# SBUF layout of the routing scratch: the region shared by the hot-expert transposes, the packed cold buffer and the cold-tile bookkeeping

A Trainium2 kernel in raw Bass, reviewed for correctness before it was run.

## The reference

~~~python
import numpy as np
import jax
import jax.numpy as jnp
def _softmax(x, axis=-1):
    return jax.nn.softmax(x, axis=axis)
def _gelu(x):
    return jax.nn.gelu(x, approximate=True)
def _silu(x):
    return jax.nn.silu(x)
def _sigmoid(x):
    return jax.nn.sigmoid(x)
def _layernorm(x, axis=-1, eps=1e-05):
    m = jnp.mean(x, axis=axis, keepdims=True)
    v = jnp.var(x, axis=axis, keepdims=True)
    return (x - m) / jnp.sqrt(v + eps)
def _scatter_add(tgt, idx, src, axis=0):
    return tgt.at[idx].add(src)
def _segment_sum(src, seg, n):
    return jax.ops.segment_sum(src, seg, n)
kernel_name = 'mk_gnn_ffn_d1_gnn_r64_720781'
def setup_inputs(seed: int=0):
    np.random.seed(seed)
    _w = jnp.asarray
    def _rec_inputs():
        import jax
        import jax.numpy as jnp
        _gk = jax.random.key(seed)
        x = -0.0003929 + 0.9999 * jax.random.normal(jax.random.fold_in(_gk, 1), (256, 1024), jnp.float32)
        src = jax.random.randint(jax.random.fold_in(_gk, 2), (8192,), 0, 256, jnp.int32)
        dst = jnp.minimum((256 * jax.random.uniform(jax.random.fold_in(_gk, 3), (8192,)) ** 2.0).astype(jnp.int32), 16383)
        _o = jnp.argsort(dst, stable=True)
        src = src[_o]
        dst = dst[_o]
        return (x, src, dst)
    x, src, dst = _rec_inputs()
    def _L0_gnn_setup():
        import jax, jax.numpy as jnp
        import numpy as np
        NH, NO = (64, 192)
        N = NH + NO
        E_HH, E_OO, E_HO = (128, 640, 256)
        E = E_HH + E_OO + E_HO
        D = 1024
        key = jax.random.key(seed)
        ks = jax.random.split(key, 12)
        w = lambda k, s: jax.random.normal(k, s, jnp.float32) * 0.02
        return {'n_f': jax.random.normal(ks[0], (N, D), jnp.float32), 'W_hh': w(ks[1], (2 * D, D)), 'b_hh': jnp.zeros((D,), jnp.float32), 'W_oo': w(ks[2], (2 * D, D)), 'b_oo': jnp.zeros((D,), jnp.float32), 'W_ho': w(ks[3], (2 * D, D)), 'b_ho': jnp.zeros((D,), jnp.float32), 'W_a': w(ks[4], (D, 1)), 'b_a': jnp.zeros((1,), jnp.float32), 'W_hn': w(ks[5], (2 * D, D)), 'b_hn': jnp.zeros((D,), jnp.float32), 'W_on': w(ks[6], (2 * D, D)), 'b_on': jnp.zeros((D,), jnp.float32), 'edge_src': jax.random.randint(ks[7], (E,), 0, N, jnp.int32), 'edge_dst': jax.random.randint(ks[8], (E,), 0, N, jnp.int32)}
    _L0_gnn_all = _L0_gnn_setup()
    _L0_gnn_in = {k: v for k, v in _L0_gnn_all.items() if k in ('W_hh', 'b_hh', 'W_oo', 'b_oo', 'W_ho', 'b_ho', 'W_a', 'b_a', 'W_hn', 'b_hn', 'W_on', 'b_on')}
    del _L0_gnn_all
    def _L0_ffn_setup():
        import jax, jax.numpy as jnp
        import numpy as np
        TOP_K = 4
        key = jax.random.key(seed)
        ks = jax.random.split(key, 5)
        B, T, D = (2, 1024, 1024)
        P, PD = (256, 32)
        return {'x': jax.random.normal(ks[0], (B, T, D), dtype=jnp.float32), 'hasher_w': jax.random.normal(ks[1], (PD, D), dtype=jnp.float32) * 0.03, 'keys': jax.random.normal(ks[2], (P, PD), dtype=jnp.float32) * 0.1, 'values_down': jax.random.normal(ks[3], (P, D, PD), dtype=jnp.float32) * 0.01, 'values_up': jax.random.normal(ks[4], (P, PD, D), dtype=jnp.float32) * 0.01, 'scale': jnp.full((1,), 0.1, dtype=jnp.float32)}
    _L0_ffn_all = _L0_ffn_setup()
    _L0_ffn_in = {k: v for k, v in _L0_ffn_all.items() if k in ('hasher_w', 'keys', 'values_down', 'values_up', 'scale')}
    del _L0_ffn_all
    return {'x': x, 'src': src, 'dst': dst, 'L0_gnn_W_hh': _L0_gnn_in['W_hh'], 'L0_gnn_b_hh': _L0_gnn_in['b_hh'], 'L0_gnn_W_oo': _L0_gnn_in['W_oo'], 'L0_gnn_b_oo': _L0_gnn_in['b_oo'], 'L0_gnn_W_ho': _L0_gnn_in['W_ho'], 'L0_gnn_b_ho': _L0_gnn_in['b_ho'], 'L0_gnn_W_a': _L0_gnn_in['W_a'], 'L0_gnn_b_a': _L0_gnn_in['b_a'], 'L0_gnn_W_hn': _L0_gnn_in['W_hn'], 'L0_gnn_b_hn': _L0_gnn_in['b_hn'], 'L0_gnn_W_on': _L0_gnn_in['W_on'], 'L0_gnn_b_on': _L0_gnn_in['b_on'], 'L0_ffn_hasher_w': _L0_ffn_in['hasher_w'], 'L0_ffn_keys': _L0_ffn_in['keys'], 'L0_ffn_values_down': _L0_ffn_in['values_down'], 'L0_ffn_values_up': _L0_ffn_in['values_up'], 'L0_ffn_scale': _L0_ffn_in['scale']}
def reference(x, src, dst, L0_gnn_W_hh, L0_gnn_b_hh, L0_gnn_W_oo, L0_gnn_b_oo, L0_gnn_W_ho, L0_gnn_b_ho, L0_gnn_W_a, L0_gnn_b_a, L0_gnn_W_hn, L0_gnn_b_hn, L0_gnn_W_on, L0_gnn_b_on, L0_ffn_hasher_w, L0_ffn_keys, L0_ffn_values_down, L0_ffn_values_up, L0_ffn_scale):
    import jax
    import jax.numpy as jnp
    def _L0_gnn_ref(n_f, W_hh, b_hh, W_oo, b_oo, W_ho, b_ho, W_a, b_a, W_hn, b_hn, W_on, b_on, edge_src, edge_dst):
        import jax, jax.numpy as jnp
        import numpy as np
        NH, NO = (64, 192)
        N = NH + NO
        E_HH, E_OO, E_HO = (128, 640, 256)
        E = E_HH + E_OO + E_HO
        D = 1024
        feat = jnp.concatenate([n_f[edge_src], n_f[edge_dst]], axis=1)
        e_hh = jax.nn.relu(feat[:E_HH] @ W_hh + b_hh)
        e_oo = jax.nn.relu(feat[E_HH:E_HH + E_OO] @ W_oo + b_oo)
        e_ho = jax.nn.relu(feat[E_HH + E_OO:] @ W_ho + b_ho)
        e_f = jnp.concatenate([e_hh, e_oo, e_ho], axis=0)
        logit = (e_f @ W_a + b_a)[:, 0]
        m = jax.lax.stop_gradient(jax.ops.segment_max(logit, edge_dst, num_segments=N))
        ex = jnp.exp(logit - m[edge_dst])
        den = jax.ops.segment_sum(ex, edge_dst, num_segments=N)
        alpha = ex / den[edge_dst]
        z_f = jax.ops.segment_sum(alpha[:, None] * n_f[edge_src], edge_dst, num_segments=N)
        nf2 = jnp.concatenate([n_f, z_f], axis=1)
        h_new = jax.nn.relu(nf2[:NH] @ W_hn + b_hn)
        o_new = jax.nn.relu(nf2[NH:] @ W_on + b_on)
        return jnp.concatenate([h_new, o_new], axis=0)
    def _L0_ffn_ref(x, hasher_w, keys, values_down, values_up, scale):
        import jax, jax.numpy as jnp
        import numpy as np
        TOP_K = 4
        h = jnp.einsum('btd,pd->btp', x, hasher_w)
        sim = jnp.einsum('btp,np->btn', h, keys)
        vals, idx = jax.lax.top_k(sim, TOP_K)
        w = jax.nn.softmax(vals, axis=-1)
        out = jnp.zeros_like(x)
        for k in range(TOP_K):
            ik = idx[..., k]
            vd = values_down[ik]
            vu = values_up[ik]
            proj = jax.nn.silu(jnp.einsum('btd,btdp->btp', x, vd))
            o = jnp.einsum('btp,btpd->btd', proj, vu)
            out = out + o * w[..., k:k + 1]
        return x + out * scale
    x = x + _L0_gnn_ref(_layernorm(x, axis=-1), L0_gnn_W_hh, L0_gnn_b_hh, L0_gnn_W_oo, L0_gnn_b_oo, L0_gnn_W_ho, L0_gnn_b_ho, L0_gnn_W_a, L0_gnn_b_a, L0_gnn_W_hn, L0_gnn_b_hn, L0_gnn_W_on, L0_gnn_b_on, src, dst)
    x = x + _L0_ffn_ref(_layernorm(x, axis=-1)[None], L0_ffn_hasher_w, L0_ffn_keys, L0_ffn_values_down, L0_ffn_values_up, L0_ffn_scale)[0]
    return x
_drawn_inputs = setup_inputs
def setup_inputs(seed=0):
    import zlib
    import numpy as np
    out = dict(_drawn_inputs(seed))
    spreads = {'L0_gnn_b_hh': (0.0, 2.0),
     'L0_gnn_b_oo': (0.0, 2.0),
     'L0_gnn_b_ho': (0.0, 2.0),
     'L0_gnn_b_hn': (0.0, 0.1),
     'L0_gnn_b_on': (0.0, 0.1)}
    factors = {'L0_gnn_W_hh': 64.0,
     'L0_gnn_W_oo': 40.526,
     'L0_ffn_hasher_w': 8.0,
     'L0_ffn_keys': 8.0,
     'L0_ffn_values_down': 8.0,
     'L0_ffn_values_up': 8.0}
    for name, (base, spread) in spreads.items():
        noise = np.random.default_rng([zlib.crc32(name.encode()), seed]).standard_normal(out[name].shape)
        drawn = base * np.exp(spread * noise) if base else spread * noise
        out[name] = jnp.asarray(drawn.astype(out[name].dtype))
    for name, factor in factors.items():
        out[name] = (out[name] * factor).astype(out[name].dtype)
    return out
~~~

## The kernel before

This version passed the check below.

Parts that the change does not touch are left out, as marked.

~~~python
from contextlib import ExitStack
import concourse.bass as bass
from concourse import mybir
from concourse.alu_op_type import AluOpType as ALU
F32 = mybir.dt.float32
F32R = mybir.dt.float32r
BF16 = mybir.dt.bfloat16
F16 = mybir.dt.float16
I32 = mybir.dt.int32
U32 = mybir.dt.uint32
ACT = mybir.ActivationFunctionType
RMAX = bass.bass_isa.ReduceOp.max
P = 128
N = 256
NT = N // P
D = 1024
C = D // P
HALF = 512
NH = 64
TURNED = 2 * N
TURNED_OWN = TURNED + P
E = 8192
ET = E // P
HEAD = 6
FIRST_TILE = [0, 1, HEAD]
JT = ET - HEAD
NBK = 16
WN = JT + NBK
MOST = WN - 1
COLS = HEAD + WN
IN_NF = 32
IN_RAW = 16
CHUNK = 4
REGS = 8
EARLY = 3
ROW_SETS = 4
COL_SETS = 6
ROW = 80
CHUNKS = (JT + CHUNK - 1) // CHUNK
STACK_BASE = (0, 64, 128, 192)
STACK_HI = (0, 64, 0, 64)
STACK_BLOCK = (0, 1, 2, 3)
PART = 16
ACT_WINDOWS = 48
PEN = 4
PIECES = 4
POOL_TURN = {28 + n: 14 + 2 * n for n in range(2 * PIECES)}
XP = 256
PD = 32
TOPK = 4
GX = 16
UNIT = 4096
WUNITS = 20
SLOT_W = WUNITS // 2
XT = XP // 2
PER = 12
TWINS = PER // 2
FIXED = GX // 2
HOTS = 3
HOT = HOTS * PER
FIRST_COLD = GX + HOT
COLD = (XP - FIRST_COLD) // PER
PAIRS = (COLD + 1) // 2
SLOTS = 64
PERW = PER * PD
BLK = PERW // P
SMALL = PERW * C
RAWS = 3
BATCHES = (PAIRS + 1) // 2
EPS = 1e-5
NEVER = -3.0e38
BLOCKS = GX * PD // P
def gnn_ffn(nc, x, src, dst, W_hh, b_hh, W_oo, b_oo, W_ho, b_ho, W_a, b_a, W_hn, b_hn, W_on, b_on,
            hasher_w, keys, values_down, values_up, scale, out):
    ctx = ExitStack()
    with ctx:
        def sb(name, shape, dt=F32, where=ctx):
            return where.enter_context(nc.sbuf_tensor(name, shape, dt))
        def sem(name):
            return ctx.enter_context(nc.semaphore(name))
        with ExitStack() as beneath:
            below_first = sb("below_first", [P, SMALL], F32, beneath)
            sum_hi = sb("sum_hi", [P, D], F32R, beneath)[:]
            below_second = sb("below_second", [P, SMALL], F32, beneath)
            sum_lo = sb("sum_lo", [P, D], F32R, beneath)[:]
        raw = sb("raw", [P, 2, UNIT])
        whi = sb("whi", [P, 2, UNIT], F32R)
        wlo = sb("wlo", [P, 2, UNIT], F32R)
        with ExitStack() as beneath:
            ring = sb("ring", [P, 2, 4, P], F32R, beneath)
        with ExitStack() as beneath:
            keep = sb("keep", [P, 5, JT], F32, beneath)
        xt = sb("xt", [P, NT, D])
        wa_b = xt[:, 1, :]
        with ExitStack() as beneath:
            put = sb("put", [P, 2, N], F32R, beneath)
            packed_odd = sb("packed_odd", [P, 2 * BLK * 3 * SLOTS], F32R, beneath)
        nf = sb("nf", [P, NT, D])
        nT = sb("nT", [P, C, TURNED_OWN], F32R)
        iota = sb("iota", [P, N])
        iota16 = sb("iota16", [P, N], F16)
        small = sb("small", [P, 48])
        node, block_pos, rel_neg, spare, row_no, scale_b, ba_b = (
            small[:, a:b] for a, b in ((0, 2), (2, 6), (6, 7), (7, 8), (8, 9), (9, 10), (10, 11)))
        sel_ones = small[0:5, 11:12]
        ident = sb("ident", [P, P])
        ident16 = sb("ident16", [P, P], F16)
        ones16 = sb("ones16", [P, P], F16)
        below16 = sb("below16", [P, P], F16)
        stats = sb("stats", [P, NT, 2, 6])
        mv = sb("mv", [P, NT, 2])
        ln = sb("ln", [P, 5, NT])
        with ExitStack() as ordering:
            pick = sb("pick", [P, NT, COLD, SLOTS], F32R, ordering)
            key_row = sb("key_row", [P, XT], F32, ordering)
            tie_row = sb("tie_row", [P, XT], F32, ordering)
            before16 = sb("before16", [P, XT], F16, ordering)
            at_rank = sb("at_rank", [P, XT], F16, ordering)
            junk = sb("junk", [P, NT * TOPK, XT], BF16, ordering)
            key_col = sb("key_col", [P, 1], F32, ordering)
            rank_col = sb("rank_col", [P, 1], F32, ordering)
            twin_no = sb("twin_no", [P, 1], F16, ordering)
            twin_i = sb("twin_i", [P, NT, 8], I32, ordering)
            twin_f = sb("twin_f", [P, NT, 8], F32, ordering)
            twin16 = sb("twin16", [P, NT, 8], F16, ordering)
            second = sb("second", [P, NT, 8], F32, ordering)
            rank_k = sb("rank_k", [P, NT, TOPK], F32, ordering)
            route_k = sb("route_k", [P, NT, TOPK, GX], F32, ordering)
        sel = sb("sel", [5, 5, P], F32R)
        with ExitStack() as beside:
            win_rows = sb("win_rows", [P, 4, ROW], I32, beside)
        bias_hi = sb("bias_hi", [5, D], F32R)
        bias_lo = sb("bias_lo", [5, D], F32R)
        segmax = sb("segmax", [P, N])
        segall = sb("segall", [P, N])
        logit = sb("logit", [P, COLS])
        peak = sb("peak", [P, COLS])
        ex = sb("ex", [P, COLS])
        ex_16 = sb("ex_16", [P, COLS], F16)
        ex_lo = sb("ex_lo", [P, COLS])
        idx_col = sb("idx_col", [P, 2, ET])
        slot_idx = sb("slot_idx", [P, 2, WN])
        slot_idx16 = sb("slot_idx16", [P, 2, WN], F16)
        bucket_first = sb("bucket_first", [P, NBK])
        with ExitStack() as first:
            ohx = sb("ohx", [P, 2, 8, P], F32R, first)
            idx_b = sb("idx_b", [P, 2, HEAD * P], I32, first)
            chunk_row = sb("chunk_row", [P, ROW_SETS, CHUNK, P], F16, first)
        with ExitStack() as routing:
            sim = sb("sim", [P, NT, XP], F32, routing)
            route = sb("route", [P, NT, XP], F32, routing)
            act_g = sb("act_g", [P, NT, GX * PD], F32, routing)
            gw = sb("gw", [P, NT, GX * PD], F32, routing)
            with ExitStack() as hot:
                gT_hi = sb("gT_hi", [P, 2 * PERW], F32R, hot)
                gT_lo = sb("gT_lo", [P, 2 * PERW], F32R, hot)
            packed_even = sb("packed_even", [P, 2 * BLK * 3 * SLOTS], F32R, routing)
            spare_hot = sb("spare_hot", [P, 4 * PERW - 6 * BLK * SLOTS], F32, routing)
            present = sb("present", [P, 2, NT, COLD], F32, routing)
            present16 = sb("present16", [P, NT, COLD], F16, routing)
            taken = sb("taken", [P, NT, COLD], F32, routing)
        rtmp = sim
        pen = sb("pen", [P, WN, NH], BF16)
        oh_src = sb("oh_src", [P, WN, NH], F16)
        with ExitStack() as early:
            idx_rows = sb("idx_rows", [ET, 2, P], I32, early)
            idx_rowf = sb("idx_rowf", [ET, 2, P], F32, early)
            bias = sb("bias", [5, D], F32, early)
        with ExitStack() as edge:
            tab_src = sb("tab_src", [P, 4, D], F32R, edge)
            with ExitStack() as sorting:
                block2 = sb("block2", [P, 2, JT], F32, sorting)
                bucket = sb("bucket", [P, JT], F32, sorting)
                in_bucket = sb("in_bucket", [P, NBK, JT], F16, sorting)
                count16 = sb("count16", [JT, NBK], F16, sorting)
                earlier = sb("earlier", [JT, NBK, JT], F16, sorting)
                total = sb("total", [P, NBK], F32, sorting)
                total_i = sb("total_i", [P, NBK], I32, sorting)
                windows = sb("windows", [P, 3, NBK], F32, sorting)
                place = sb("place", [P, NBK, JT], F32, sorting)
                slot = sb("slot", [P, JT], F32, sorting)
                slot_i = sb("slot_i", [P, 3, JT], I32, sorting)
            tab_dst = sb("tab_dst", [P, 4, D], F32R, edge)
            with ExitStack() as looped:
                node_tail = sb("node_tail", [P, WN - IN_NF - IN_RAW, P], BF16, looped)
            chunk_gap = sb("chunk_gap", [P, CHUNK, WN], F16, edge)
            part_idx = sb("part_idx", [P, 2, WN], F16, edge)
            head_gap = sb("head_gap", [P, 4, P], F16, edge)
        fold = nf[:, 0, :]
        chunk_col = nf[:].rearrange("p t n -> p (t n)").bitcast(F16)[:, 0:COL_SETS * CHUNK * 2 * WN]\
            .rearrange("p (s j n) -> p s j n", s=COL_SETS, j=CHUNK)
        node_first = nf[:].rearrange("p t n -> p (t n)").bitcast(BF16).rearrange("p (w e) -> p w e", e=P)
        node_last = raw[:, 1, 0:D].bitcast(BF16).rearrange("p (w e) -> p w e", e=P)
        def node_hot(w, count=1):
            kept, at = ((node_first, w) if w < IN_NF else (node_tail, w - IN_NF) if w < WN - IN_RAW
                        else (node_last, w - (WN - IN_RAW)))
            some = kept[:, at:at + count, :]
            return some[:, 0, :] if count == 1 else some
        pen_head = segall
        gap = segall[:].bitcast(F16)
        ex_hi = logit
        win_block = (ex, ex_lo)
        win_row = win_rows[64:65, :, :]
        head_pick = ohx[:, 1, 0:4, :].rearrange("p a e -> p (a e)")
        src_rows = tab_src[:].rearrange("p b n -> p (b n)")
        dst_rows = tab_dst[:].rearrange("p b n -> p (b n)")
        feat_hi = tab_dst[:, 0:2, :].rearrange("p a (c e) -> p (a c) e", e=P)
        feat_lo = tab_dst[:, 2:4, :].rearrange("p a (c e) -> p (a c) e", e=P)
        nf_hi, nf_lo = (wlo[:, 1, NT * D * k:NT * D * (k + 1)].rearrange("p (t n) -> p t n", t=NT) for k in range(2))
        seg_top = bucket_first[0:NH, 0:4]
        seg_part = bucket_first[0:NH, 4:8].bitcast(BF16)[:, 0:4]
        seg_rest = bucket_first[0:NH, 8:12]
        seg_rows = bucket_first[:, 12:16].bitcast(BF16).rearrange("p (b k) -> p b k", k=2)
        ones = sb("ones", [P, P])
        hash_w = sb("hash_w", [PD, D])
        hash2 = sb("hash2", [P, C, 2 * PD], F32R)
        keys_n = sb("keys_n", [P, NT, 2 * PD])
        keysT = sb("keysT", [2 * PD, XP])
        with ExitStack() as late:
            pT = sb("pT", [P, NT, N], F32, late)
            rden = sb("rden", [P, N], F32, late)
            with ExitStack() as pairs:
                head_src = sb("head_src", [P, HEAD, N], F16, pairs)
                head_dst = sb("head_dst", [P, HEAD, 4, 2, NH], F16, pairs)
                oh_dst = sb("oh_dst", [P, WN, 2, NH], F16, pairs)
            junk2 = oh_dst[:, 0:8, :, :].bitcast(BF16).rearrange("p (s k) a n -> p s (k a n)", s=4)
            spread_out = oh_dst[:].rearrange("p w a n -> p (w a n)").bitcast(F32)
            block_peak = spread_out[:, 512:512 + 8 * ROW].rearrange("p (w b) -> p w b", b=8)
            in_block = spread_out[:, 1152:1152 + 4 * ROW].rearrange("p (w b) -> p w b", b=4)
            seg_diag = spread_out[0:NH, 1472:1472 + N].rearrange("p (b n) -> p b n", b=4)
            zT = sb("zT", [P, C, TURNED], F32R, late)
        hT_sb = sb("hT_sb", [2 * PD, N])
        with ExitStack() as static:
            gT_first_hi = sb("gT_first_hi", [P, BLOCKS, N], F32R, static)
            gT_first_lo = sb("gT_first_lo", [P, BLOCKS, N], F32R, static)
            chosen16 = sb("chosen16", [P, NT, TOPK, XT], F16, static)
        cold_even = sb("cold_even", [P, C * 4 * 2 * SLOTS], F32R)
        raw_third = sb("raw_third", [P, SMALL])
        top = sb("top", [P, NT, 8])
        topi = sb("topi", [P, NT, 8], U32)
        topf = sb("topf", [P, NT, 8])
        tope = sb("tope", [P, NT, 8])
        tsum = sb("tsum", [P, NT, 2])
        by_rank = sb("by_rank", [1, XT - FIXED], I32)
        cold_route = sb("cold_route", [P, PAIRS, PER])
        cold_x = [part.rearrange("p (c j a s) -> p c j a s", c=C, j=4, a=2)
                  for part in (cold_even[:], nT[:].rearrange("p c n -> p (c n)")[:, 0:C * 4 * 2 * SLOTS])]
        packed = [g[:].rearrange("p (a b q s) -> p a b q s", a=2, b=BLK, q=3) for g in (packed_even, packed_odd)]
        last_hi, last_lo = (cold_even[:, k * D:(k + 1) * D] for k in range(2))
        before_silu, other_half = act_g[:, 1, 0:PERW], gw[:, 1, 0:PERW]
        rows_hi2, rows_lo2 = ([w[:, t, SMALL:UNIT].rearrange("p (c q) -> p c q", c=C) for t in range(NT)]
                              for w in (whi, wlo))
        ps = ctx.enter_context(nc.psum_tensor("ps", [P, 8 * HALF], F32))
        def bank(b, n=1):
            return ps[:, b * HALF:(b + n) * HALF]
        def pairs_hl(b):
            return bank(4 + b)[0:NH, :].rearrange("p (k a n) -> p k a n", k=4, a=2)
        turned_cn = [[bank(b, 2).rearrange("p (c n) -> p c n", c=C) for b in both] for both in ((0, 2), (6, 2))]
        high_cn = bank(4, 4).rearrange("p (c n) -> p c n", c=C)
        x_loaded = [sem(f"x_loaded{t}") for t in range(NT)]
        idx_loaded = sem("idx_loaded")
        small_loaded = sem("small_loaded")
        edge_loaded = sem("edge_loaded")
        first_batch = sem("first_batch")
        batch_loaded = sem("batch_loaded")
        loaded = [sem(f"loaded{s}") for s in range(2)]
        loaded_late = [sem(f"loaded_late{s}") for s in range(2)]
        hi_ready = [sem(f"hi_ready{s}") for s in range(2)]
        lo_ready = [sem(f"lo_ready{s}") for s in range(2)]
        used = [sem(f"used{s}") for s in range(2)]
        consts = sem("consts")
        pool_chain = sem("pool_chain")
        chain = sem("chain")
        var_ready = sem("var_ready")
        root_ready = sem("root_ready")
        norm_ready = sem("norm_ready")
        nfhi_ready = sem("nfhi_ready")
        nflo_ready = sem("nflo_ready")
        turned = sem("turned")
        turned_hi = sem("turned_hi")
        turned_lo = sem("turned_lo")
        both_ready = sem("both_ready")
        picker_ready = sem("picker_ready")
        feat_done = sem("feat_done")
        feathi_ready = sem("feathi_ready")
        featlo_ready = sem("featlo_ready")
        idx_float = sem("idx_float")
        bucket_ready = sem("bucket_ready")
        counted = sem("counted")
        counts_ready = sem("counts_ready")
        ranked = sem("ranked")
        rank_out = sem("rank_out")
        headdst_pool = sem("headdst_pool")
        headgap_ready = sem("headgap_ready")
        headdst_act = sem("headdst_act")
        sorted_ready = sem("sorted_ready")
        windows_ready = sem("windows_ready")
        pair_column = sem("pair_column")
        row_ready = sem("row_ready")
        far_ready = sem("far_ready")
        srccol_ready = sem("srccol_ready")
        dstcol_ready = sem("dstcol_ready")
        permuted = sem("permuted")
        part_out = sem("part_out")
        decoded = sem("decoded")
        bcast_done = sem("bcast_done")
        win_pen = sem("win_pen")
        win_same = sem("win_same")
        win_src = sem("win_src")
        head_ready = sem("head_ready")
        headsrc_ready = sem("headsrc_ready")
        headdst_ready = sem("headdst_ready")
        smallT = sem("smallT")
        small_ready = sem("small_ready")
        table_done = sem("table_done")
        tabhi_ready = sem("tabhi_ready")
        tablo_ready = sem("tablo_ready")
        onehot_ready = sem("onehot_ready")
        gap_ready = sem("gap_ready")
        gathered = sem("gathered")
        pen_ready = sem("pen_ready")
        dot_done = sem("dot_done")
        seg_done = sem("seg_done")
        hot_kept = sem("hot_kept")
        seg_turned = sem("seg_turned")
        diag_ready = sem("diag_ready")
        seg_spread = sem("seg_spread")
        segrows_ready = sem("segrows_ready")
        blocks_peaked = sem("blocks_peaked")
        nf_again = sem("nf_again")
        first_done = sem("first_done")
        fold_ready = sem("fold_ready")
        peak_done = sem("peak_done")
        diff_ready = sem("diff_ready")
        ex_ready = sem("ex_ready")
        ex_split = sem("ex_split")
        exhi_ready = sem("exhi_ready")
        oh_ready = sem("oh_ready")
        oh_act = sem("oh_act")
        bias_ready = sem("bias_ready")
        x_again = sem("x_again")
        hash_loaded = sem("hash_loaded")
        hash_turned = sem("hash_turned")
        hash_ready = sem("hash_ready")
        paired = sem("paired")
        pT_hi = sem("pT_hi")
        pT_ready = sem("pT_ready")
        den_ready = sem("den_ready")
        den_taken = sem("den_taken")
        zn_ready = sem("zn_ready")
        z_ready = sem("z_ready")
        zhi_ready = sem("zhi_ready")
        zlo_ready = sem("zlo_ready")
        folded = sem("folded")
        x2_ready = sem("x2_ready")
        hT_done = sem("hT_done")
        hT_copied = sem("hT_copied")
        sim_done = sem("sim_done")
# ... lines 359 to 441 left out
        def ring_half(t, n, j):
            if t is raw:
                flat = raw_ring[n % RAWS]
                if n in down_units:
                    return flat.rearrange("p (n c w) -> p c n w", n=PER, c=C)[:, 4 * j:4 * j + 4, :, :]
                return flat.rearrange("p (b h n) -> p b h n", b=BLK, h=2)[:, :, j, :]
            flat = t[:, n % 2, j * SMALL // 2:(j + 1) * SMALL // 2]
            return flat.rearrange("p (c n w) -> p c n w", c=4, n=PER) if n in down_units else\
                flat.rearrange("p (b n) -> p b n", b=BLK)
        def up_bank(i):
            return 4 if i == PAIRS - 1 else 6
# ... lines 453 to 472 left out
        def _(sp):
# ... lines 474 to 506 left out
            for n, (kind, k) in enumerate(units):
# ... lines 508 to 515 left out
                down = raw_ring[n % RAWS].rearrange("p (m k n) -> p m k n", m=TWINS, k=2)
                up = raw_ring[n % RAWS].rearrange("p (b d) -> p b d", b=BLK)
                for q, twin in enumerate(twins):
                    if n in down_units:
# ... lines 520 to 530 left out
        def _(pool):
# ... lines 532 to 640 left out
            def choose(pair):
                for j in (2 * pair + a for a in sides(pair)):
                    for t in range(NT):
                        last = nc.gpsimd.tensor_scalar(pick[:, t, j, :], iota16[:, 1:SLOTS + 1], taken[:, t, j:j + 1], None,
                                                       ALU.is_equal)
                last.then_inc(pick_ready, 1)
# ... lines 647 to 663 left out
            for i in range(2):
                for part in range(2):
                    last = nc.gpsimd.tensor_scalar(packed[i][:, part, :, 1, :],
                                                   iota[:, 0:SLOTS].unsqueeze(1).to_broadcast([P, BLK, SLOTS]),
                                                   0.0, None, ALU.mult)
            last.then_inc(zeros_ready, 1)
        @block.scalar
        def _(act):
# ... lines 672 to 875 left out
            def hot_silu(u):
                n = hot_down_unit(u)
                act.wait_ge(used[n % 2], 2 * turn_of(n) + 2)
                nc.scalar.activation(act_g[:, :, 0:PERW], bank(4, 2).rearrange("p (t n) -> p t n", t=NT)[:, :, 0:PERW],
                                     ACT.Silu).then_inc(silu_ready, 1)
            def send_across(i, a):
                n = down_unit(i, a)
                act.wait_ge(used[n % 2], 2 * turn_of(n) + 2)
                to, other = (slice(a * SLOTS, (a + 1) * SLOTS), slice((1 - a) * SLOTS, (2 - a) * SLOTS))
                nc.scalar.activation(other_half[to, :], bank(4 + a)[other, 0:PERW], ACT.Copy).then_inc(lo_across, 1)
            def cold_silu(i):
                rows = slice(0, len(sides(i)) * SLOTS)
                act.wait_ge(down_added, 2 * i + len(sides(i)))
                nc.scalar.activation(act_g[rows, 0, 0:PERW], before_silu[rows, :], ACT.Silu).then_inc(silu_ready, 1)
            def gT_hi_part(g, to, turned_cols):
                act.wait_ge(gT_done, g + 1)
                nc.scalar.activation(to, turned_cols, ACT.Copy).then_inc(gThi_ready, 1)
            def cold_gT_hi(i):
                act.wait_ge(gT_done, 1 + HOTS + i + 1)
                some = slice(0, len(sides(i)))
                nc.scalar.activation(packed[i % 2][:, 0, :, 0:3:2, :][:, :, some, :],
                                     bank(4)[:, 0:PERW].rearrange("p (b t s) -> p b t s", b=BLK, t=2)[:, :, some, :],
                                     ACT.Copy).then_inc(gThi_ready, 1)
            def x_hi_part(b, step):
# ... lines 900 to 904 left out
            def put_part(i):
                act.wait_ge(put_turned, i + 1)
                if i == 0:
                    act.wait_ge(x3_ready, NT)
                rows = slice(0, len(sides(i)) * SLOTS)
                nc.scalar.activation(put[rows, i % 2, :], bank(5)[rows, 0:N], ACT.Copy).then_inc(put_ready, 1)
            def sum_hi_part(i, h):
# ... lines 912 to 922 left out
            ring_hi(2, (1,))
            gT_hi_part(1, gT_hi[:], bank(6, 2)[:, 0:2 * PERW])
            ring_hi(3, (0,))
            hot_silu(1)
            ring_hi(3, (1,))
            ring_hi(4, (0,))
            gT_hi_part(2, gT_hi[:], bank(6, 2)[:, 0:2 * PERW])
            ring_hi(4, (1,))
            ring_hi(5, (0,))
            hot_silu(2)
            ring_hi(5, (1,))
            ring_hi(6, (0,))
            gT_hi_part(3, gT_hi[:], bank(6, 2)[:, 0:2 * PERW])
            ring_hi(6, (1,))
            x_hi_part(0, 0)
# ... lines 938 to 980 left out
        def _(dve):
# ... lines 982 to 1427 left out
            def cold_weights(n):
                dve.wait_ge(weights_moved, n + 1)
                for a in range(2):
                    some = slice(4 * n, 4 if n == 0 else (COLD + 1 - a) // 2)
                    count = some.stop - some.start
                    rows = slice(a * SLOTS, (a + 1) * SLOTS)
                    last = nc.vector.tensor_copy(cold_route[rows, some, :],
                                                 bank(7)[rows, XP:XP + 2 * PER * count]
                                                 .rearrange("p (i a e) -> p i a e", a=2, e=PER)[:, :, a, :])
                last.then_inc(weights_ready, 1)
            def add_down(i, a):
                dve.wait_ge(lo_across, 2 * i + a + 1)
                rows = slice(a * SLOTS, (a + 1) * SLOTS)
                nc.vector.tensor_tensor(before_silu[rows, :], bank(4 + a)[rows, 0:PERW], other_half[rows, :], ALU.add)\
                    .then_inc(down_added, 1)
            def interleaved(rows, t):
                return [g[rows, t, 0:PERW].rearrange(order, b=BLK, k=2, m=2)
                        for g, order in ((gw, "p (b k w m) -> p m b k w"), (act_g, "p (b m k w) -> p m b k w"))]
            def hot_weigh(u):
                dve.wait_ge(silu_ready, 2 + u)
                first = GX + u * PER
                for t in range(NT):
                    to, of = interleaved(slice(0, P), t)
                    w = route[:, t, first:first + PER].rearrange("p (b m k) -> p m b k", b=BLK, m=2)
                    for m in range(2):
                        last = nc.vector.tensor_tensor(to[:, m], of[:, m],
                                                       w[:, m].unsqueeze(3).to_broadcast([P, BLK, 2, PD]), ALU.mult)
                last.then_inc(gw_ready, 1)
            def weigh(g, count, first):
# ... lines 1457 to 1463 left out
            def cold_weigh(i):
                dve.wait_ge(silu_ready, 1 + HOTS + i + 1)
                count = len(sides(i)) * SLOTS
                to, of = interleaved(slice(0, count), 0)
                w = cold_route[0:count, i, :].rearrange("p (b m k) -> p m b k", b=BLK, m=2)
                for m in range(2):
                    last = nc.vector.tensor_tensor(to[:, m], of[:, m],
                                                   w[:, m].unsqueeze(3).to_broadcast([count, BLK, 2, PD]), ALU.mult)
                last.then_inc(gw_ready, 1)
            def gT_lo_part(g, to, part_hi, turned_cols):
# ... lines 1474 to 1480 left out
            def cold_gT_lo(i):
                dve.wait_ge(gThi_ready, 1 + HOTS + i + 1)
                some = slice(0, len(sides(i)))
                of_hi, of_lo = (packed[i % 2][:, part, :, 0:3:2, :][:, :, some, :] for part in range(2))
                nc.vector.tensor_tensor(of_lo, bank(4)[:, 0:PERW].rearrange("p (b t s) -> p b t s", b=BLK, t=2)[:, :, some, :],
                                        of_hi.bitcast(F32), ALU.subtract).then_inc(gTlo_ready, 1)
            def x_lo_part(b, step):
# ... lines 1488 to 1509 left out
            ring_lo(2)
            gT_lo_part(1, gT_lo[:], gT_hi[:], bank(6, 2)[:, 0:2 * PERW])
            ring_lo(3, (0,))
            hot_weigh(1)
            ring_lo(3, (1,))
            cold_weights(0)
            ring_lo(4, (0,))
            gT_lo_part(2, gT_lo[:], gT_hi[:], bank(6, 2)[:, 0:2 * PERW])
            ring_lo(4, (1,))
            ring_lo(5, (0,))
            hot_weigh(2)
            ring_lo(5, (1,))
            ring_lo(6, (0,))
            gT_lo_part(3, gT_lo[:], gT_hi[:], bank(6, 2)[:, 0:2 * PERW])
            ring_lo(6, (1,))
            x_lo_part(0, 0)
# ... lines 1526 to 1573 left out
        def _(pe):
# ... lines 1575 to 1924 left out
            def up_static():
                pe.wait_ge(gTlo_ready, 1)
                for b in range(BLOCKS):
# ... lines 1928 to 1934 left out
                    if b % 2 == 1:
                        last.then_inc(used[1], 1)
            part_hi, part_lo = ([w[:, s, 0:SMALL].rearrange("p (k n) -> p k n", n=PERW) for s in range(2)]
                                for w in (whi, wlo))
            chunk_hi, chunk_lo = ([w[:, s, 0:SMALL].rearrange("p (k n) -> p k n", n=HALF) for s in range(2)]
                                  for w in (whi, wlo))
            hot_hi, hot_lo = (g[:].rearrange("p (b n) -> p b n", b=BLK) for g in (gT_hi, gT_lo))
            def part_ready(n, j):
                pe.wait_ge(lo_ready[n % 2], 2 * turn_of(n) + j + 1)
            def hot_down(u):
                n = hot_down_unit(u)
                for c in range(C):
                    if c % 4 == 0:
                        part_ready(n, c // 4)
                    for t in range(NT):
                        last = three(bank(4 + t)[:, 0:PERW], nT[:, c, t_hi[t]], nT[:, c, t_lo[t]],
                                     part_hi[n % 2][:, c, :], part_lo[n % 2][:, c, :], start=c == 0, stop=c == C - 1)
                    if c % 4 == 3:
                        last.then_inc(used[n % 2], 1)
            def hot_turn(u):
                pe.wait_ge(gw_ready, 2 + u)
                for b in range(BLK):
                    for t in range(NT):
                        last = transpose(ps[:, 6 * HALF + b * N + t * P:6 * HALF + b * N + (t + 1) * P],
                                         gw[:, t, b * P:(b + 1) * P])
                last.then_inc(gT_done, 1)
            def hot_up(u, between=None):
                n = hot_up_unit(u)
                pe.wait_ge(gTlo_ready, 2 + u)
                for k in range(2 * BLK):
                    h, b = k // BLK, k % BLK
                    if b == 0:
                        part_ready(n, h)
                    for t in range(NT):
                        last = three(bank(2 * t + h), hot_hi[:, b, t_hi[t]], hot_lo[:, b, t_hi[t]],
                                     chunk_hi[n % 2][:, k, :], chunk_lo[n % 2][:, k, :], start=False, stop=False)
                    if k % BLK == BLK - 1:
                        last.then_inc(used[n % 2], 1)
                    if between and k % 2 == 1:
                        between(k // 2)
            def move_rows(b, step, i=None):
# ... lines 1976 to 1978 left out
                for parts, to, moved, evacuated in ((rows_hi2, 4, xhi_moved, xhi_ready), (rows_lo2, 5, xlo_moved, xlo_ready)):
                    if count:
                        pe.wait_ge(evacuated, count)
                    for k in range(2):
                        for t in range(NT):
                            last = nc.tensor.matmul(bank(to)[:, k * N:k * N + tiles * SLOTS], parts[t][:, 2 * step + k, :],
                                                    pick[:, t, 4 * b:4 * b + tiles, :].rearrange("p j s -> p (j s)"),
                                                    start=t == 0, stop=t == NT - 1)
                    last.then_inc(moved, 1)
            def move_weights(n):
                some = range(4 * n, 4 if n == 0 else PAIRS)
                pe.wait_ge(pick_ready, some.stop)
                for i in some:
                    count = len(sides(i))
                    o = bank(7)[0:count * SLOTS, XP + (i - 4 * n) * 2 * PER:XP + ((i - 4 * n) * 2 + count) * PER]
                    for t in range(NT):
                        theirs = route[:, t, FIRST_COLD:XP].rearrange("p (e j k) -> p j e k", j=COLD, k=2)
# ... lines 1996 to 1998 left out
            def turn_picks(i):
                pe.wait_ge(down_added, 2 * i + len(sides(i)))
                count = len(sides(i)) * SLOTS
                for t in range(NT):
                    last = transpose(bank(5)[0:count, t * P:(t + 1) * P], pick[:, t, 2 * i:2 * i + len(sides(i)), :]
                                     .rearrange("p j s -> p (j s)").bitcast(F32))
                last.then_inc(put_turned, 1)
            def cold_down(i, a):
# ... lines 2007 to 2009 left out
                for c in range(C):
                    if c % 4 == 0:
                        part_ready(n, c // 4)
                    rows = cold_x[i // 2 % 2][:, c, 2 * (i % 2) + a, :, :].rearrange("p a s -> p (a s)")
                    nc.tensor.matmul(bank(4 + a)[:, 0:PERW], rows, part_hi[n % 2][:, c, :], start=c == 0, stop=False)
                    last = nc.tensor.matmul(bank(4 + a)[:, 0:PERW], rows, part_lo[n % 2][:, c, :], start=False, stop=c == C - 1)
                    if c % 4 == 3:
                        last.then_inc(used[n % 2], 1)
            def cold_turn(i):
                pe.wait_ge(gw_ready, 1 + HOTS + i + 1)
                count = len(sides(i)) * SLOTS
                for b in range(BLK):
                    last = transpose(bank(4)[:, b * P:b * P + count], gw[0:count, 0, b * P:(b + 1) * P])
                last.then_inc(gT_done, 1)
            def cold_up(i, a):
# ... lines 2025 to 2028 left out
                for h in range(2):
                    part_ready(n, h)
                    o = bank(up_bank(i) + h)
                    for b in range(BLK):
                        g_hi, g_lo = (packed[i % 2][:, part, b, a:a + 2, :].rearrange("p q s -> p (q s)") for part in range(2))
                        last = three(o, g_hi, g_lo, chunk_hi[n % 2][:, h * BLK + b, :], chunk_lo[n % 2][:, h * BLK + b, :],
                                     start=a == 0 and b == 0, stop=a == sides(i)[-1] and b == BLK - 1)
                    last.then_inc(used[n % 2], 1)
            def scatter(i):
# ... lines 2038 to 2148 left out
            for h in range(2):
                for rows, ready in ((last_hi, sumhi_ready), (last_lo, sumlo_ready)):
                    pe.wait_ge(ready, 2 * (PAIRS - 1) + h + 1)
                    for t in range(NT):
                        last = nc.tensor.matmul(bank(2 * t + h), put[0:SLOTS, (PAIRS - 1) % 2, t_hi[t]],
                                                rows[0:SLOTS, h * HALF:(h + 1) * HALF], start=False, stop=rows is last_lo)
                        if rows is last_lo:
                            last.then_inc(summed, 1)
_INS = ['x', 'src', 'dst', 'L0_gnn_W_hh', 'L0_gnn_b_hh', 'L0_gnn_W_oo', 'L0_gnn_b_oo', 'L0_gnn_W_ho', 'L0_gnn_b_ho',
        'L0_gnn_W_a', 'L0_gnn_b_a', 'L0_gnn_W_hn', 'L0_gnn_b_hn', 'L0_gnn_W_on', 'L0_gnn_b_on', 'L0_ffn_hasher_w',
        'L0_ffn_keys', 'L0_ffn_values_down', 'L0_ffn_values_up', 'L0_ffn_scale']
def kernel(**inputs):
# ... lines 2161 to 2166 left out
    for name in _INS:
        a = _np.ascontiguousarray(inputs[name])
        arrays[f"in_{name}_dram"] = a
        args.append(nc.dram_tensor(f"in_{name}_dram", a.shape, _mybir.dt.from_np(a.dtype), kind="ExternalInput").ap())
    out = nc.dram_tensor("out_0_dram", (N, D), _mybir.dt.float32, kind="ExternalOutput").ap()
# ... lines 2172 to 2175 left out
~~~

## The change

The kernel stacks short-lived tensors at the same SBUF addresses through nested ExitStacks. `packed_even` is meant to reuse the bytes of `gT_hi` and `gT_lo` once the hot experts are done. The change drops `spare_hot`, a tensor that no instruction names, so that `present`, `present16` and `taken` follow `packed_even` directly and the routing scratch takes fewer bytes. No instruction, wait or increment is altered.

~~~diff
--- before.py
+++ after.py
@@ -154,9 +154,8 @@
             with ExitStack() as hot:
                 gT_hi = sb("gT_hi", [P, 2 * PERW], F32R, hot)
                 gT_lo = sb("gT_lo", [P, 2 * PERW], F32R, hot)
             packed_even = sb("packed_even", [P, 2 * BLK * 3 * SLOTS], F32R, routing)
-            spare_hot = sb("spare_hot", [P, 4 * PERW - 6 * BLK * SLOTS], F32, routing)
             present = sb("present", [P, 2, NT, COLD], F32, routing)
             present16 = sb("present16", [P, NT, COLD], F16, routing)
             taken = sb("taken", [P, NT, COLD], F32, routing)
         rtmp = sim
~~~

## The check

The check is the build for the chip, then a run in the instruction-level simulator with its race detector on. The run must end, and the outputs must be finite and agree with the reference within bounds. The ways it can end:

A. it passes
B. a data race: two accesses to the same memory (SBUF, PSUM or DRAM) that nothing orders, a PSUM bank conflict among them
C. a semaphore race: a wait that different increments can meet, or an increment or clear that is not ordered with a wait and can change what the wait sees
D. deadlock or hang: instructions wait on each other for ever, whether the build finds the cycle, the simulator stops, or the run times out
E. NaN or inf turns up in an output or on the way
F. wrong values: finite, but they differ from the reference by more than the check allows
G. a read of memory that was never written or still holds another tile's data, or an access out of bounds
H. the build refuses the kernel: no space, an operand or instruction that the hardware rules do not allow, or a check of the builder such as low-precision accumulation
I. the chip stops the program with an error

## The review, before the run

**Addresses.** `PERW` = 12·32 = 384, `BLK` = 3 and `SLOTS` = 64. `gT_hi` and `gT_lo` are 768 words per partition each. The `hot` stack closes after them, so the next allocation starts again at `gT_hi`.

Counted from the start of the pair, `gT_hi` is words 0–767 and `gT_lo` is 768–1535. `packed_even` is 2·3·3·64 = 1152 words, so it ends inside `gT_lo`. `spare_hot` was 1536 − 1152 = 384 words, exactly the rest of `gT_lo`. It was never accessed, but it kept the next three tensors off live bytes.

With `COLD` = 17, `present` is 68 words, `present16` is 17 and `taken` is 34. Up to alignment, they now sit at words 1152–1219, 1220–1236 and 1237–1270. All three lie inside `gT_lo`, at about its columns 384–502.

**Writer of the shared bytes.** VectorE calls `gT_lo_part(1, gT_lo[:], gT_hi[:], ...)`, and again for 2 and 3. Each call targets the whole 768-column tensor, so every word of `taken` is overwritten.

**Reader of `taken`.** GpSimd's `choose(pair)` compares `iota16[:, 1:SLOTS + 1]` with `taken[:, t, j:j + 1]` for nine pairs, then `last.then_inc(pick_ready, 1)`. Pairs 0–7 take four instructions each and pair 8 takes two, 34 reads in all.

**What orders the two.** The visible waits behind the first `gT_lo` write are:
- `gT_hi_part(1, ...)` waits for `gT_done` 2;
- `hot_turn(0)` waits for `gw_ready` 2;
- `hot_weigh(0)` waits for `silu_ready` 2;
- `hot_silu(0)` waits for `used`, incremented by `hot_down(0)`.

`hot_down(0)` waits on the weight ring through `part_ready`. None of these names `pick_ready`.

The visible consumers of `pick_ready` come later or elsewhere. `move_weights(0)` waits only for 4 of the nine increments, and VectorE meets its result in `cold_weights(0)`, after `gT_lo_part(1)`, `ring_lo(3, (0,))`, `hot_weigh(1)` and `ring_lo(3, (1,))`. `move_weights(1)` needs all nine.

So nothing visible puts the last `choose` reads before VectorE's first write of `gT_lo`. The Trainium skill's architecture overview says engines run their own streams and meet only at semaphores, so program position gives no order here.

`taken` itself must be complete before `gT_lo_part(1)`. `cold_weights(0)` depends on picks, and nothing on VectorE between `gT_lo_part(1)` and it computes `taken`. Its value is therefore live across the first `gT_lo` write, and this is a write-after-read hazard between VectorE and GpSimd.

**If timing were unlucky.** `taken` would hold small residuals of `gw`. `is_equal` against 1..64 would then match almost nothing, and tokens would vanish from cold tiles. That would be wrong values, but the race detector should object to the unordered pair first.

**Checked and found safe.**
- Space: `routing` overlays `pen` plus `oh_src`, 4736 words. Its extent was about 4727 and is now 4608, so nothing overflows, and its stack closes before `pen` is allocated, so later addresses do not move.
- `packed_even` over `gT_hi` and the first half of `gT_lo`: same addresses as before. The zero fill and cold writes keep the ordering that passed.
- `present` and `present16`: they feed the computation of `taken`, so their uses probably finish before the hot sequence. That code is not visible, and they matter less than `taken`.
- Semaphore counts, PSUM banks, shapes and dtypes are untouched, so there is no new deadlock, semaphore race or operand refusal.
- Uninitialised reads: every overlapped byte has been written by some owner, so NaN fill is not the likely symptom.

**Least trusted place.** The reads of `taken` in `choose` against the write in `gT_lo_part(1, ...)`. A pass would need a hidden wait for all nine picks ahead of the hot phase, and the split thresholds of `move_weights` argue against one.

Chances: A 5%, B 84%, C 1%, D 1%, E 1%, F 6%, G 1%, H 1%, I 0%.

Forecast: B.

## The result

The version failed with a data race.

~~~text
RaceCondition: Single-core race (core 0)
WRITE(gT_lo) without proper synchronization with prior op READ(taken) which is Pool instruction #295, but this WRITE is only synchronized with Pool instructions through #293.
Prior Instruction I-2297 :  PL TensorScalarPtr wait:S[taken_ready]>=1 out=[dt.float32r@pick_set:[[2176, 128], [1, 64]]] in=[dt.float16@iota16_set+1:[[256, 128], [1, 64]], dt.float32@taken_set:[[34, 128], [1, 1]]] op0=AluOpType.is_equal reverse0=False op1=AluOpType.bypass reverse1=False apply_transpose=False is_tensor_scalar_addr=False is_scalar_tensor_tensor=False is_tensor_tensor_scan=False negate_second_output=False 
Current Instruction I-5083 : DVE TensorTensor wait:S[gThi_ready]>=2 out=[dt.float32r@gT_lo_set:[[768, 128], [1, 768]]] in=[dt.float32@ps_set+3072:[[4096, 128], [1, 768]], dt.float32@gT_hi_set:[[768, 128], [1, 768]]] op=AluOpType.subtract  update:S[gTlo_ready]++1
~~~

## The repair

A later version passed the same check. Against the failing version:

~~~diff
--- before.py
+++ after.py
@@ -148,19 +148,19 @@
             chunk_row = sb("chunk_row", [P, ROW_SETS, CHUNK, P], F16, first)
         with ExitStack() as routing:
             sim = sb("sim", [P, NT, XP], F32, routing)
             route = sb("route", [P, NT, XP], F32, routing)
             act_g = sb("act_g", [P, NT, GX * PD], F32, routing)
             gw = sb("gw", [P, NT, GX * PD], F32, routing)
             with ExitStack() as hot:
                 gT_hi = sb("gT_hi", [P, 2 * PERW], F32R, hot)
                 gT_lo = sb("gT_lo", [P, 2 * PERW], F32R, hot)
-            packed_even = sb("packed_even", [P, 2 * BLK * 3 * SLOTS], F32R, routing)
+            packed_even = sb("packed_even", [P, 4 * PERW], F32R, routing)
             present = sb("present", [P, 2, NT, COLD], F32, routing)
             present16 = sb("present16", [P, NT, COLD], F16, routing)
             taken = sb("taken", [P, NT, COLD], F32, routing)
         rtmp = sim
         pen = sb("pen", [P, WN, NH], BF16)
         oh_src = sb("oh_src", [P, WN, NH], F16)
         with ExitStack() as early:
             idx_rows = sb("idx_rows", [ET, 2, P], I32, early)
             idx_rowf = sb("idx_rowf", [ET, 2, P], F32, early)
@@ -238,19 +238,19 @@
         top = sb("top", [P, NT, 8])
         topi = sb("topi", [P, NT, 8], U32)
         topf = sb("topf", [P, NT, 8])
         tope = sb("tope", [P, NT, 8])
         tsum = sb("tsum", [P, NT, 2])
         by_rank = sb("by_rank", [1, XT - FIXED], I32)
         cold_route = sb("cold_route", [P, PAIRS, PER])
         cold_x = [part.rearrange("p (c j a s) -> p c j a s", c=C, j=4, a=2)
                   for part in (cold_even[:], nT[:].rearrange("p c n -> p (c n)")[:, 0:C * 4 * 2 * SLOTS])]
-        packed = [g[:].rearrange("p (a b q s) -> p a b q s", a=2, b=BLK, q=3) for g in (packed_even, packed_odd)]
+        packed = [g.rearrange("p (a b q s) -> p a b q s", a=2, b=BLK, q=3) for g in (packed_even[:, 0:6 * BLK * SLOTS], packed_odd[:])]
         last_hi, last_lo = (cold_even[:, k * D:(k + 1) * D] for k in range(2))
         before_silu, other_half = act_g[:, 1, 0:PERW], gw[:, 1, 0:PERW]
         rows_hi2, rows_lo2 = ([w[:, t, SMALL:UNIT].rearrange("p (c q) -> p c q", c=C) for t in range(NT)]
                               for w in (whi, wlo))
         ps = ctx.enter_context(nc.psum_tensor("ps", [P, 8 * HALF], F32))
         def bank(b, n=1):
             return ps[:, b * HALF:(b + n) * HALF]
         def pairs_hl(b):
             return bank(4 + b)[0:NH, :].rearrange("p (k a n) -> p k a n", k=4, a=2)
~~~

## Which parts matter

Each of these was run through the same check:

- only the part of the repair at lines 157 to 157 (from `packed_even = sb("packed_even", [P, 2 * BLK * 3 * SLOTS], F32R, routin`) of the failing version: was refused by the build ("ValueError: Cannot solve for s in group ["a", "b", "q", "s"]. input_dims = [["p"], ["a", "b", "q", "s"]], input_shape = [128, 1536], assignments = {"a": 2, "b": 3, "q": 3} /   line 2171, in kernel: gnn_ffn(nc, *args, out) /   line 247, in gnn_ffn: packed = [g[:].rearrange("p (a b q s) -> p a b q s", a=2, b=BLK, q=3) for g in (packed_even, packed_odd)]")
- only the part of the repair at lines 247 to 247 (from `packed = [g[:].rearrange("p (a b q s) -> p a b q s", a=2, b=BLK, q=3) `) of the failing version: failed with a data race, as before

## Why

**Fault.** The deleted line `spare_hot = sb("spare_hot", [P, 4 * PERW - 6 * BLK * SLOTS], F32, routing)` declared a tensor that no instruction named. Its work was done by its size.

The `hot` stack closes after `gT_hi` and `gT_lo`, so `packed_even` starts again at the address of `gT_hi`. With `PERW` = 384, `BLK` = 3 and `SLOTS` = 64, the pair takes 768 + 768 = 1536 words per partition. `packed_even` takes 1152, and `spare_hot` took the other 384, which ended exactly where `gT_lo` ends.

Without it, `present` (68 words), `present16` (17) and `taken` (34) start at word 1152. They end near word 1271, wholly inside `gT_lo` (words 768 to 1535). Alignment padding is not shown, but about 265 words remain before the end of `gT_lo`.

**How the message arises.** The current instruction waits for `gThi_ready` at 2, reads PSUM from word 3072 (bank 6) and writes all 768 columns of `gT_lo`. That matches `gT_lo_part(1, gT_lo[:], gT_hi[:], bank(6, 2)[:, 0:2 * PERW])`.

The prior instruction is an `is_equal` from `choose`. It carries the wait on `taken_ready`, and neither its `pick` output nor its `taken` input carries an offset, while `iota16_set+1` does. It is therefore t = 0, j = 0, the first read that `choose(0)` makes of `taken`.

The chain behind the write is:
- `gT_hi_part(1, ...)` waits for `gT_done` 2;
- `hot_turn(0)` waits for `gw_ready` 2;
- `hot_weigh(0)` waits for `silu_ready` 2;
- `hot_silu(0)` waits for `used`.

None of these waits names `pick_ready`. On VectorE, `cold_weights(0)`, which waits for weights that were moved with the picks, comes after `gT_lo_part(1)`. The tool agrees: the write "is only synchronized with Pool instructions through #293", and the read is #295. This is a write after a read, between VectorE and GpSimd, with nothing ordering them.

**Repair.** The line `packed_even = sb("packed_even", [P, 4 * PERW], F32R, routing)` removes the race. It widens `packed_even` to 1536 words and puts the three bookkeeping tensors back past the end of `gT_lo`, at the addresses of the version that passed. This is a real cure, because the bytes are now disjoint. No wait or increment was added.

The change to `packed` does not act on the race. Run alone, it failed with a data race as before. It is needed because the first line breaks the old view: 1536 is not a multiple of 2·3·3 = 18, and the build refused the first line alone with "Cannot solve for s in group". Slicing `packed_even[:, 0:6 * BLK * SLOTS]` gives the view its 1152 words again. Writing `packed_odd[:]` in the list only moves the indexing.

Restoring the `spare_hot` line gives back the version that passed.

**Not settled.** Only one unordered pair is reported. By the message the write is ordered behind no Pool instruction after #293, so the later `choose` reads are not ordered ahead of it either. The runs do not show whether the later writes of `gT_lo`, or `present` and `present16`, also raced. Making VectorE wait for all `PAIRS` picks before `gT_lo_part(1)`, in place of moving the bytes, was not run.

## On a chip

Harm is possible on a chip: the Trainium skill's architecture overview says that engines run their own streams and that unsynchronised access to the same memory is a real hazard, so VectorE could overwrite `taken` before GpSimd has read it. By the code, `is_equal` would then compare slot numbers with residuals of `gw`, and tokens would drop out of the cold tiles. Whether GpSimd would ever be late enough is not shown.

## The review in hindsight

The review was right in both cause and letter. The deciding step was to ask what the unnamed tensor held in place. It computed `spare_hot` as 1536 − 1152 = 384 words, "exactly the rest of `gT_lo`", and laid the next three tensors out inside `gT_lo`. It then followed the waits behind `gT_lo_part(1)` and found none on `pick_ready`. The tool named the same write and the same reader.

One claim was true but weaker than the outcome. The review said that nothing "puts the last `choose` reads before VectorE's first write of `gT_lo`" and leaned on the split thresholds of `move_weights`. The reported read is the first one of `choose(0)`. The review's own observation that `cold_weights(0)` comes after `gT_lo_part(1)` on VectorE already pointed to the stronger claim: none of the visible waits covers any pick. The thresholds answered a separate doubt, a hidden wait ahead of the hot phase, because the calls of `move_weights` are not printed.

Its remark that `routing` lies under `pen` and `oh_src` also holds: that stack closes before `pen` is allocated, so the deletion moved nothing that comes later.

## What to carry to other kernels

Where tensors are stacked at shared addresses, a tensor that no instruction names may still be padding that keeps its neighbours off live bytes. Before deleting or resizing one, recompute the offset of every tensor allocated after it in that stack, list what else lives at the new addresses, and find the wait that orders each new pair of users. When padding is folded into a neighbour, check every whole-tensor view of that neighbour, since its size must still divide.
